# A change to a kernel

A Trainium2 kernel in raw Bass. Each change is traced through the code before it is run; then its result is given, and at the end why.

## The inputs

From the reference program:

~~~python
kernel_name = 'mk_xattn_ffn_d1_seqx_r2_837a37'
~~~

The reference program's inputs, by name, type and shape:

~~~text
x: float32 [4, 1024, 1024]
ctx_1024: float32 [4, 1024, 512]
L0_xattn_in_proj_w: float32 [1024, 512]
L0_xattn_conv_w: float32 [1024, 4]
L0_xattn_conv_b: float32 [1024]
L0_xattn_x_proj_w: float32 [64, 1024]
L0_xattn_dt_proj_w: float32 [1024, 32]
L0_xattn_dt_proj_b: float32 [1024]
L0_xattn_A_log: float32 [1024, 16]
L0_xattn_D: float32 [1024]
L0_ffn_switch_w: float32 [8, 1048576]
L0_ffn_switch_b: float32 [8]
L0_ffn_w1: float32 [8, 64, 64]
L0_ffn_b1: float32 [8, 64]
L0_ffn_w2: float32 [8, 64, 64]
L0_ffn_b2: float32 [8, 64]
L0_ffn_w3: float32 [1024, 1024]
L0_ffn_b3: float32 [1024]
~~~

## The kernel

This version passes the check below. Parts that the changes do not touch are left out, as marked.

~~~python
from contextlib import ExitStack
import concourse.bass as bass
from concourse import mybir
F32 = mybir.dt.float32
U32 = mybir.dt.uint32
ALU = mybir.AluOpType
ACT = mybir.ActivationFunctionType
AX = mybir.AxisListType
P = 128
NB, L, DI, DM = 4, 1024, 1024, 512
T = 512
TH = L // T
TB = T // P
J = DI // P
N = 16
DR = 32
DC = 4
E = 8
HD = 64
DK = DM // P
EPS = 1e-5
PAIRS = N // 2
HL = DC - 1
SD = 128
SWL = DI // SD
QD = 512
NQ = DI // QD
RA = 4
RH = 3
SLOTS = PAIRS
STEPS = TH * J
ALL = NB * STEPS
AHEAD = 10
UR = 10
POOLED = ()
NV = N - len(POOLED)
# ... lines 37 to 42 stand in the diff
def pooled(n):
    return n % 2 == 1 and n // 2 in POOLED
VEC = [n for n in range(N) if not pooled(n)]
class Schedule:
    def __init__(self):
        self.slots = [[[] for _ in range(STEPS * SLOTS if b < NB else TAIL)] for b in range(NB + 1)]
        rows = []
        for b in range(NB):
            self.scan(b, rows)
        for b in range(1, NB):
            self.forward(b, rows)
        for b in range(NB):
# ... lines 55 to 67 stand in the diff
                for what, *args in slot:
                    for name, bank in self.banks(b, what, args):
                        self.use[(b, *name)] = (bank, uses[bank])
                        uses[bank] += 1
    def add(self, b, t, *what):
        self.slots[b][t].append(what)
    def scan(self, b, rows):
        for st in range(STEPS):
            t, g = SLOTS * st, STEPS * b + st
            if st % J == J - 1 and 0 < g < ALL - AHEAD + 1:
                self.add(b, t, "in_proj", st - 1)
            if g + 1 < ALL:
                self.add(b, t + 1 + conv_slot(st), "v", st)
            self.add(b, t + 4, "zT", st)
            if st % J == J - 2 and g + J < ALL:
                self.add(b, t + 6, "x_proj", st // J)
                self.add(b, t + 7, "x_proj_end", st // J)
            if g + AHEAD < ALL and st % J != J - 2:
                self.add(b, t + 6, "in_proj", st)
# ... lines 87 to 218 left out
def build(nc, x, ctxT, w_inT, conv_w, conv_b, x_projT, dt_projT, dt_b, A_log, D, sw, sw_b,
# ... lines 220 to 222 left out
    with ExitStack() as ctx:
        def sb(name, shape, dt=F32):
            return ctx.enter_context(nc.sbuf_tensor(name, shape, dt))
        counts = []
        def sem(name, start=0):
            s = ctx.enter_context(nc.semaphore(name))
            counts.append((s, 1 + start))
            return s
# ... lines 231 to 235 left out
        xpw = sb("xpw", [P, J, DR + 2 * N])
        dtw = sb("dtw", [P, DI])
        cw = sb("cw", [P, J, DC])
        cb = sb("cb", [P, J])
        Dv = sb("Dv", [P, J])
        Av = sb("Av", [P, J * N])
        b1c = sb("b1c", [P, E])
        b2c = sb("b2c", [P, E])
        b3c = sb("b3c", [P, J])
        swb = sb("swb", [P, E])
        ctxs = sb("ctxs", [P, DK, T])
        win = sb("win", [P, 2, DK, P])
# ... lines 248 to 253 left out
        Bb = sb("Bb", [P, N, T])
        Cb = sb("Cb", [P, N, T])
# ... lines 256 to 265 left out
        mv1 = sb("mv1", [P, J, 2])
# ... lines 267 to 269 left out
        bst = sb("bst", [P, 2, 6])
# ... lines 271 to 279 left out
        w1s = sb("w1s", [P, 2, HD])
        w2s = sb("w2s", [P, HD])
        b1s = sb("b1s", [P, 1])
        b2s = sb("b2s", [P, 1])
        xT = sb("xT", [P, J, T])
        hs = sb("hs", [P, 2, T])
        w3h = sb("w3h", [P, J, QD])
        res = sb("res", [P, 2, QD])
        bcs = dtw[P - 2 * N:P, 0:T]
        w12 = hs[:].rearrange("p i (e f) -> p i e f", e=E)
# ... lines 290 to 295 stand in the diff
        tail_rows = [ctxs[:].rearrange("p (r k) t -> p r (k t)", r=2)[:, i] for i in range(2)] \
            + [Bb[:, 0:8, :].rearrange("p (r n) t -> p r (n t)", r=4)[:, i] for i in range(4)]
        hs_tail = sww[:, 1].rearrange("p e d -> p (e d)").rearrange("p (i t) -> p i t", i=2)
        w3_tail = Cb[:, 0:J, :]
        xT_tail = u[:, UR - J:UR, :]
        wt = sww[:, 0].rearrange("p e s -> p (e s)")[:, 0:E * HD].rearrange("p (e f) -> p e f", e=E)
        dense = ctx.enter_context(nc.psum_tensor("dense", [P, 8, T], F32))
# ... lines 303 to 309 stand in the diff
        bc_loaded = [sem(f"bc_loaded{q}") for q in range(PAIRS)]
        xz_loaded = sem("xz_loaded")
        xt_loaded = sem("xt_loaded")
# ... lines 313 to 326 left out
        a_ready = sem("a_ready")
        evac = [sem(f"evac{s}") for s in range(8)]
        xin_done = sem("xin_done", start=1)
# ... lines 330 to 335 left out
        u_done = sem("u_done")
# ... lines 337 to 354 left out
        ln1_step = sem("ln1_step")
        ln1_rs = sem("ln1_rs")
        ln1_done = sem("ln1_done")
        row_free = [sem(f"row_free{p}") for p in (0, 1)]
# ... lines 359 to 368 left out
        sel_step = sem("sel_step")
        renorm_done = sem("renorm_done")
        tr_done = sem("tr_done")
# ... lines 372 to 378 stand in the diff
        nc.all_engine_barrier()
        block = ctx.enter_context(nc.Block())
        def turns(slot):
# ... lines 382 to 386 left out
        def count(b, *name):
            return PLAN.use[(b, *name)][1]
        def last_step(b, st, what):
            return count(b, what, st - 1) + 1 if st else count(b - 1, what, STEPS - 1) + 1
# ... lines 391 to 438 left out
        def _(sync):
            e = sync
            def load_row(p, src):
                e.dma_start(row[:, p, :], src.rearrange("o p d -> p (o d)")).then_inc(row_loaded[p], 16)
            def load_win(G, j):
                e.dma_start(win[:, G % 2], w_inT[j]) \
                    .then_inc(win_loaded[G % 2], 16)
            def load_ctx(b, th):
                e.dma_start(ctxs[:], ctxT[b:b + 1, :, th * T:(th + 1) * T]
                            .rearrange("o (k p) t -> p (o k) t", p=P)).then_inc(ctx_loaded, 16)
            def load_bc(c, q):
                for i, dst in ((0, Bb), (N, Cb)):
                    e.dma_start(dst[:, 2 * q:2 * q + 2, :], bc_d[c:c + 1, i + 2 * q:i + 2 * q + 2, :]
                                .rearrange("o n t -> (o n) t").partition_broadcast(P)).then_inc(bc_loaded[q], 16)
            def load_xz(b, th, j):
# ... lines 454 to 498 stand in the diff
                    e.wait_ge(row_free[i % 2], 1 + ln1_fills(i - 2))
                if what == "logits":
                    e.wait_ge(sw_used, 1 + sw_index(b, k, SWL - 1) + 1)
                    if k >= TB:
                        e.wait_ge(tr_done, 1 + 2 * turn_index(b, 0, k - TB) + 2)
                if what == "turn":
                    e.wait_ge(tr_done, 1 + 2 * turn_index(b, 1, k) + 2)
            def load_x1(dst, done, b, k):
                e.wait_ge(x1_stored, 1 + 16 * (STEPS * (b + 1) if k >= TB else STEPS * b + J))
                e.dma_start(dst, x1_d[b:b + 1, k * P:(k + 1) * P, :].rearrange("o p d -> p (o d)")).then_inc(done, 16)
# ... lines 509 to 515 left out
            def slot(b, t):
# ... lines 517 to 523 left out
                if b < NB:
                    th, j = divmod(st, J)
                    if q == 5 and g + AHEAD + 1 < ALL:
                        e.wait_ge(xin_done, 1 + g + AHEAD + 1)
                        load_win(g + AHEAD + 1, (g + AHEAD + 1) % J)
                    more = c + 1 < NB * TH
                    if q == 0 and j == J - 1 and more:
                        e.wait_ge(evac[S], 1 + count(b, "x_proj", th) + 1)
# ... lines 532 to 536 left out
                    if q == 6:
                        e.wait_ge(x1_stored, 1 + 16 * g)
                        e.dma_start(xt[:], x[b:b + 1, th * T:(th + 1) * T, j * P:(j + 1) * P]
                                    .rearrange("o (k p) e -> p (o k) e", p=P)).then_inc(xt_loaded, 16)
                    if q == 7 and g + 1 < ALL:
                        e.wait_ge(zT_done, 1 + g + 1)
                        load_xz(*chunk_block(g + 1))
                    if q == 7 and j == J - 3 and b + 1 < NB:
                        e.wait_ge(xin_done, 1 + g + AHEAD + 2)
                        load_ctx(b + 1, th)
# ... lines 547 to 553 stand in the diff
                        else:
                            load_x1(row[:, i % 2, :], row_loaded[i % 2], logit_batch(b, k) if a[0] == "logits" else b - 1, k)
                    elif what == "tail_row":
                        k = a[0]
                        if k >= 2:
                            e.wait_ge(duB_done, 1 + vec_index(ALL - 1, 2 * (k - 1)))
                            e.wait_ge(duB_s_done, 1 + pool_index(ALL - 1, 2 * (k - 1)))
                        load_x1(tail_rows[k], tail_row_loaded[k], NB - 1, TB + 2 + k if k < 2 else k - 2)
                    elif what == "sw_load":
                        k, i = a
                        m = SWL * (k % TB) + i
                        ring = RING_B if k < TB else RING_A if b < NB else RING_T
                        if m >= ring:
                            e.wait_ge(sw_used, 1 + sw_index(b, k, i) - ring + 1)
                        elif k < TB:
                            if b:
                                e.wait_ge(sel_step, 1 + 9 * b)
                        elif m < RING_B:
                            e.wait_ge(sw_used, 1 + sw_index(b, TB, 0))
                        elif b < NB and m == RING_B:
# ... lines 574 to 576 left out
                        elif m < RING_B + 4 + PAIRS:
                            e.wait_ge(prod_done, 1 + 1 + PAIRS * (ALL - 1) + m - RING_B - 4 + 1)
                        else:
                            n = N // 2 + 2 * (m - RING_B - 4 - PAIRS + 1)
                            e.wait_ge(duB_done, 1 + vec_index(ALL - 1, n))
                            e.wait_ge(duB_s_done, 1 + pool_index(ALL - 1, n))
                        dst, done, _ = sw_tile(b, k, i)
                        e.dma_start(dst, sw[k * P:(k + 1) * P, i]).then_inc(done, 16)
# ... lines 585 to 593 left out
                    elif what == "w3_load":
# ... lines 595 to 599 left out
                        dst, done, _ = w3_of(b, uu, dh, c)
# ... lines 601 to 609 left out
                    elif what == "tile_out":
                        uu, dh, k = a
                        n = part_index(b, uu, dh, k, 0) // W3C
                        lo = half(uu) * T + k * P
                        e.wait_ge(evac[bank_of(b, "tile", uu, dh, k)], 1 + count(b, "tile", uu, dh, k) + 1)
# ... lines 615 to 620 left out
        def _(pool):
# ... lines 622 to 624 left out
            e.affine_select(out=ident[:], in_=ident[:], compare_op=ALU.not_equal, fill=1.0, base=0,
                            pattern=[[-1, P]], channel_multiplier=1).then_inc(ident_step, 1)
            e.wait_ge(masks, 1 + MASKS)
            def ln1_rstd(b):
# ... lines 629 to 635 stand in the diff
                e.tensor_copy(cw9[:, :, i, i:HL], cw[:, :, 0:HL - i]).then_inc(edge_step, 1)
            e.wait_ge(edge_step, 1 + 1 + HL)
            def edges(b):
                n = 3 * b + 1 + HL
                e.wait_ge(halo_done, 1 + J * (b + 1))
                e.wait_ge(col_done, 1 + J * b)
                e.tensor_tensor(edge9[:], cw9[:], halo[:].unsqueeze(2).broadcast_to([P, J, HL, HL]), ALU.mult) \
# ... lines 643 to 648 left out
                e.tensor_tensor(edge[:], edge[:], cb[:].unsqueeze(2).broadcast_to([P, J, HL]), ALU.add) \
                    .then_inc(edge_done, 1)
            def du_of(g, delta_ready):
                e.wait_ge(evac[S], delta_ready)
                e.wait_ge(du_done, 1 + g)
                e.tensor_tensor(du_s[:], delta[:, g % 2, :], u[:, g % UR, :], ALU.mult).then_inc(du_s_done, 1)
                e.wait_ge(du_s_done, 1 + g + 1)
            def times_b(g, q):
# ... lines 657 to 660 left out
                    e.wait_ge(h_done, 1 + scan_of_pooled(i - 2) + 1)
                e.tensor_tensor(duB_s[:, i % 2, :], du_s[:], Bb[:, n, :], ALU.mult).then_inc(duB_s_done, 1)
            def scan_of_pooled(i):
                g, k = divmod(i, len(POOLED))
# ... lines 665 to 671 stand in the diff
            def slot(b, t):
                st, q = divmod(t, SLOTS)
                g, c = STEPS * b + st, TH * b + st // J
                if late(b, t, 3):
# ... lines 676 to 678 left out
                if b < NB:
                    th, j = divmod(st, J)
                    s = 2 * (q % RH)
                    e.wait_ge(h_done, 1 + N * g + 2 * q + 2)
                    if th == 0:
                        e.tensor_copy(state[:, j * N + 2 * q:j * N + 2 * q + 2], h[:, s:s + 2, T - 1]) \
# ... lines 685 to 689 left out
                    e.tensor_tensor(h[:, s:s + 2, :], h[:, s:s + 2, :], Cb[:, 2 * q:2 * q + 2, :],
                                    ALU.mult).then_inc(prod_done, 1)
# ... lines 692 to 698 left out
                for what, *a in PLAN.slots[b][t]:
                    if what == "rstd":
# ... lines 701 to 708 left out
                        e.tensor_tensor(nm2[:, p, k:k + 1], mv[:, 2:3], r2[:, p, k:k + 1], ALU.mult).then_inc(nm_done, 1)
# ... lines 710 to 713 left out
        def _(pe):
            e = pe
            def in_proj(loads, par, bank, wait):
                e.wait_ge(win_loaded[par], 1 + 16 * loads)
                e.wait_ge(evac[bank], 1 + wait)
                for k in range(DK):
                    mm = e.matmul(dense[:, bank, :], win[:, par, k, :], ctxs[:, k, :],
                                  start=(k == 0), stop=(k == DK - 1))
                mm.then_inc(xin_done, 1)
            def x_proj(c, th, wait):
                e.wait_ge(u_done, 1 + J * (c + 1))
                e.wait_ge(evac[S], 1 + wait)
                x_proj_part(c, range(J // 2))
            def x_proj_part(c, blocks):
                for k in blocks:
                    mm = e.matmul(dense[0:DR + 2 * N, S, :], xpw[:, k, :], u[:, (J * c + k) % UR, :],
                                  start=(k == 0), stop=(k == J - 1))
                    if k == J - 1:
                        mm.then_inc(xdbl_done, 1)
            def before_softplus(c, j, wait):
                e.wait_ge(dtrows_done, 1 + c + 1)
                e.wait_ge(evac[S], 1 + wait)
                e.matmul(dense[:, S, :], dtw[0:DR + 1, j * P:(j + 1) * P], dtaug[:], start=True, stop=True) \
                    .then_inc(v_done, 1)
            def sum_pair(g, q):
                e.wait_ge(prod_done, 1 + 1 + PAIRS * g + q + 1)
                for i in (0, 1):
                    for k in range(TB):
                        mm = e.matmul(yT[:, k, :], h[:, 2 * (q % RH) + i, k * P:(k + 1) * P], ident[:],
# ... lines 743 to 760 stand in the diff
                th, j = divmod(st, J)
                for what, *a in PLAN.slots[b][t]:
                    name = (what, *a)
                    if what == "logit_sum":
                        e.wait_ge(lgr_done, 1 + 2 * b)
                        e.wait_ge(evac[F0], 1 + count(b, *name))
                        for k in (0, 1):
                            mm = e.matmul(dense[:, F0, 0:E], ones[:], lgr[:, k, :], start=(k == 0), stop=(k == 1))
                        mm.then_inc(lg_done, 1)
                    elif what == "turn":
                        uu, k, i = a
                        bank = bank_of(b, *name)
                        if uu == 0:
                            e.wait_ge(norm_done, 1 + f_index(b - 1, TB + k) + 1)
                            rows = row_of(b, "logits", TB + k)[0]
                        else:
                            e.wait_ge(renorm_done, 1 + TB * (b - 1) + k + 1)
                            rows = row_of(b, "turn", k)[0]
                        e.wait_ge(evac[bank], 1 + count(b, *name))
                        for n in range(J // 2):
                            d = (J // 2) * i + n
                            mm = e.transpose(dense[:, bank, n * P:(n + 1) * P], rows[:, d * P:(d + 1) * P], ident[:])
                        mm.then_inc(tr_done, 1)
                    elif what == "hidden":
                        uu, hp = a
                        if hp == 0:
                            e.wait_ge(sel_step, 1 + 9 * b)
                            for i in (0, 1):
                                last = ("turn", uu, TB - 1, i)
                                e.wait_ge(evac[bank_of(b, *last)], 1 + count(b, *last) + 1)
                        for i in (0, 1):
                            bank = bank_of(b, *name, i)
                            e.wait_ge(evac[bank], 1 + count(b, *name, i))
                            e.matmul(dense[:, bank, :], w1s[HD * i:HD * i + HD].rearrange("p k f -> p (k f)"),
                                     xT_of(b, uu)[HD * i:HD * i + HD, hp, :], start=True, stop=True).then_inc(hid_done, 1)
                    elif what == "expert_out":
                        uu, hp = a
                        bank = bank_of(b, *name)
                        for i in (0, 1):
                            made = ("hidden", uu, hp, i)
                            e.wait_ge(evac[bank_of(b, *made)], 1 + count(b, *made) + 1)
                        e.wait_ge(evac[bank], 1 + count(b, *name))
                        for i in (0, 1):
                            mm = e.matmul(dense[HD * i:HD * i + HD, bank, :], w2s[:], hs_of(b, hp)[:, i, :],
                                          start=True, stop=True)
                        mm.then_inc(o_done, 1)
                    elif what == "in_proj":
# ... lines 808 to 814 stand in the diff
                        x_proj_part(c + 1, range(J // 2, J))
                    elif what == "zT":
                        e.wait_ge(zn_done, 1 + g + 1)
                        e.wait_ge(evac[S], 1 + count(b, *name))
                        for k in range(TB):
                            mm = e.transpose(dense[:, S, k * P:(k + 1) * P], xz[:, k * P:(k + 1) * P], ident[:])
                        mm.then_inc(zT_done, 1)
                    elif what == "v":
                        bo, th2, j2 = chunk_block(g + 1)
                        before_softplus(TH * bo + th2, j2, count(b, *name))
# ... lines 825 to 836 left out
                for what, *a in PLAN.slots[b][t]:
                    if what == "logit":
# ... lines 839 to 843 left out
                        if first:
                            e.wait_ge(evac[F2], 1 + count(b, "logits", k // TB))
                        weights, loaded, value = sw_tile(b, k, i)
                        e.wait_ge(loaded, value)
                        rows = row_of(b, "logits", k)[0]
                        for n in range(SD // 32):
                            lo = i * SD + 32 * n
                            mm = e.matmul(dense[32 * n:32 * n + 32, F2, 0:32 * E], rows[:, lo:lo + 32],
                                          weights[:, :, 32 * n:32 * n + 32],
                                          start=first, stop=(k % TB == TB - 1 and i == SWL - 1))
                        mm.then_inc(sw_used, 1)
                    elif what == "tile":
                        uu, dh, k, part = a
                        bank = bank_of(b, "tile", uu, dh, k)
                        w3, loaded, value = w3_of(b, uu, dh, part)
                        if part == 0:
                            if dh == 0 and k == 0:
                                last = ("expert_out", uu, J - 1)
                                e.wait_ge(evac[bank_of(b, *last)], 1 + count(b, *last) + 1)
                            e.wait_ge(evac[bank], 1 + count(b, "tile", uu, dh, k))
                            for n in range(QD // P):
                                column = QD // P * dh + n
                                e.matmul(dense[:, bank, n * P:(n + 1) * P], b3c[:, column:column + 1].broadcast_to([P, P]),
                                         ident[:], is_transpose=True, start=(n == 0), stop=False, skip_group_check=True)
                        e.wait_ge(loaded, value)
                        for d in range(J // W3C * part, J // W3C * (part + 1)):
                            mm = e.matmul(dense[:, bank, :], xT_of(b, uu)[:, d, k * P:(k + 1) * P], w3[:, d, :],
                                          start=False, stop=(d == J - 1), skip_group_check=True)
                        mm.then_inc(part_done, 1)
            turns(slot)
# ... lines 874 to 884 stand in the diff
                    e.activation(u[:, G % UR, :], dense[:, bank, :], ACT.Identity, scale=cw[:, j, HL:DC],
                                 bias=cb[:, j:j + 1]).then_inc(first_tap, 1)
                else:
                    if j == 0:
                        e.wait_ge(edge_done, 1 + batch + 1)
                    for i in range(HL):
                        a = e.activation(u[:, G % UR, i:i + 1], dense[:, bank, i:i + 1], ACT.Identity,
                                         scale=cw[:, j, HL:DC], bias=edge[:, j, i:i + 1])
                    a.then_inc(col_done, 1)
                    e.activation(u[:, G % UR, HL:T], dense[:, bank, HL:T], ACT.Identity, scale=cw[:, j, HL:DC],
                                 bias=cb[:, j:j + 1]).then_inc(first_tap, 1)
            def silu_u(G, bank, evacs):
                e.wait_ge(evac[bank], 1 + evacs)
                e.activation(u[:, G % UR, :], u[:, G % UR, :], ACT.Silu).then_inc(u_done, 1)
            def split_rows(c):
                e.wait_ge(xdbl_done, 1 + c + 1)
                e.wait_ge(bc_stored, 1 + 16 * c)
                e.copy(dtaug[0:DR], dense[0:DR, S, :]).then_inc(dtrows_done, 1)
                e.copy(bcs, dense[DR:DR + 2 * N, S, :]).then_inc(evac[S], 1)
            def softplus_a(g, p):
                e.wait_ge(v_done, 1 + g + 1)
                e.activation(delta[:, p, :], dense[:, S, :], ACT.Abs).then_inc(sp_step, 1)
                e.wait_ge(sp_step, 1 + 3 * g + 1)
                e.activation(delta[:, p, :], delta[:, p, :], ACT.Exp, scale=-1.0).then_inc(sp_step, 1)
# ... lines 909 to 912 left out
                e.wait_ge(du_s_done, 1 + g + 1)
                e.wait_ge(duB_done, 1 + NV * g)
                e.copy(du[:], du_s[:]).then_inc(du_done, 1)
# ... lines 916 to 930 stand in the diff
                st, q = divmod(t, SLOTS)
                g, c = STEPS * b + st, TH * b + st // J
                G = g - 1 + AHEAD
                if b < NB and late(b, t, 0) and st % J == J - 1 and c + 1 < NB * TH:
                    split_rows(c + 1)
                if b < NB and late(b, t, conv_slot(st)) and G < ALL:
                    e.wait_ge(du_s_done, 1 + g)
                    tap_one(G, S, *chunk_block(G))
                if b < NB:
                    th, j = divmod(st, J)
# ... lines 941 to 947 stand in the diff
                            dst = dense[:, M1, :]
                        else:
                            i = vec_index(g, n)
                            if i >= RA:
                                e.wait_ge(h_done, 1 + N * ((i - RA) // NV) + VEC[(i - RA) % NV] + 1)
                            dst = dA[:, i % RA, :]
                        e.activation(dst, delta[:, st % 2, :], ACT.Exp,
                                     scale=Av[:, j * N + n:j * N + n + 1]).then_inc(dA_done, 1)
# ... lines 956 to 961 left out
                    if q == SLOTS - 1 and g + 1 < ALL:
                        copy_du(g + 1)
                    if q == 4 and g + 1 < ALL:
                        e.wait_ge(du_s_done, 1 + g)
                        softplus_a(g + 1, (st + 1) % 2)
# ... lines 967 to 973 stand in the diff
                            .then_inc(evac[S], 1)
                        exp_ln_table()
                for what, *a in PLAN.slots[b][t]:
                    if what == "norm":
                        k = a[0]
                        lb = logit_batch(b, k)
                        rows = row_of(b, "logits", k)[0]
                        e.wait_ge(nm_done, 1 + f_index(lb, k) + 1)
                        e.activation(rows, rows, ACT.Identity, scale=r2[:, lb % 2, k:k + 1],
                                     bias=nm2[:, lb % 2, k:k + 1]).then_inc(norm_done, 1)
                    elif what == "pexp":
                        e.wait_ge(route_step, 1 + 5 * (b - 1) + 2)
                        e.activation(rt[:, 1, :], rt[:, 0, :], ACT.Exp, bias=rt[:, 6, 0:1],
                                     accum_out=rt[:, 6, 1:2]).then_inc(pexp_done, 1)
                    elif what == "renorm":
                        k = a[0]
                        rows, loaded, value = row_of(b, "turn", k)
                        e.wait_ge(loaded, value)
                        e.activation(rows, rows, ACT.Identity, scale=r2[:, (b - 1) % 2, k:k + 1],
                                     bias=nm2[:, (b - 1) % 2, k:k + 1]).then_inc(renorm_done, 1)
                    elif what == "turned":
                        uu, k, i = a
                        bank = bank_of(b, "turn", *a)
# ... lines 997 to 1001 left out
                        e.copy(xT_of(b, uu)[:, (J // 2) * i:(J // 2) * (i + 1), k * P:(k + 1) * P],
                               dense[:, bank, :].rearrange("p (d t) -> p d t", t=P)).then_inc(evac[bank], 1)
                    elif what == "gelu":
# ... lines 1005 to 1009 left out
                        for i in (0, 1):
                            bank = bank_of(b, "hidden", uu, hp, i)
                            e.wait_ge(hid_done, 1 + 2 * n + i + 1)
                            e.activation(hs_of(b, hp)[:, i, :], dense[:, bank, :], ACT.Gelu, bias=b1s[:]) \
                                .then_inc(evac[bank], 1)
                        if b < NB:
                            exp_ln_table()
            turns(slot)
        @block.vector
        def _(dve):
# ... lines 1020 to 1022 left out
            e.memset(dtaug[DR:DR + 1], 1.0).then_inc(masks, 1)
            for i in range(E):
                e.memset(iota[:, i:i + 1], float(i)).then_inc(set_up, 1)
            e.wait_ge(ident_step, 3)
            e.wait_ge(set_up, 1 + E)
            e.tensor_copy(diag[:], ident[:, 0:32]).then_inc(set_up, 1)
# ... lines 1029 to 1036 stand in the diff
                s = HL - k
                i = e.scalar_tensor_tensor(out=u[:, G % UR, s:T], in0=dense[:, bank, 0:T - s], scalar=cw[:, j, k:k + 1],
                                           in1=u[:, G % UR, s:T], op0=ALU.mult, op1=ALU.add)
                if k:
                    i.then_inc(conv_step, 1)
                else:
                    i.then_inc(evac[bank], 1)
            def ln1_stats(b, k, fill):
                p = fill % 2
                n = 3 * J * b + 3 * k
                e.wait_ge(row_loaded[p], 1 + 16 * (fill // 2 + 1))
                e.bn_stats(bst[:, 0, :], row[:, p, 0:T]).then_inc(ln1_step, 1)
                e.bn_stats(bst[:, 1, :], row[:, p, T:DI]).then_inc(row_free[p], 1)
                e.wait_ge(ln1_step, 1 + n + 1)
                e.wait_ge(row_free[p], 1 + ln1_fills(fill))
                e.bn_aggr(mv1[:, k, :], bst[:].rearrange("p a b -> p (a b)")).then_inc(ln1_step, 1)
                e.wait_ge(ln1_step, 1 + n + 2)
                e.tensor_scalar(mv1[:, k, 1:2], mv1[:, k, 1:2], EPS, None, ALU.add).then_inc(ln1_step, 1)
                e.wait_ge(ln1_step, 1 + n + 3)
            def ln1_shift(b):
                e.wait_ge(ln1_rs, 1 + b + 1)
                e.scalar_tensor_tensor(out=nm1[:], in0=mv1[:, :, 0], scalar=-1.0, in1=r1[:], op0=ALU.mult,
                                       op1=ALU.mult).then_inc(ln1_done, 1)
                e.wait_ge(ln1_done, 1 + b + 1)
            def softplus_c(g, p, waits):
                e.wait_ge(sp_step, 1 + 3 * g + 3)
# ... lines 1063 to 1080 stand in the diff
                    e.tensor_tensor(szT[:], yT[:], szT[:], ALU.mult).then_inc(yg_done, 1)
                for what, *a in PLAN.slots[b][t]:
                    if what == "stats":
                        k = a[0]
                        f = f_index(logit_batch(b, k), k)
                        rows, loaded, value = row_of(b, "logits", k)
                        e.wait_ge(loaded, value)
                        for i in (0, 1):
                            e.bn_stats(bst[:, i, :], rows[:, i * T:(i + 1) * T]).then_inc(mv_step, 1)
                        e.wait_ge(mv_step, 1 + 5 * f + 2)
                        e.wait_ge(nm_done, 1 + f)
                        e.bn_aggr(mv[:, 0:2], bst[:].rearrange("p a b -> p (a b)")).then_inc(mv_step, 1)
                        e.wait_ge(mv_step, 1 + 5 * f + 3)
                        e.tensor_scalar(mv[:, 1:2], mv[:, 1:2], EPS, None, ALU.add).then_inc(mv_step, 1)
                        e.tensor_scalar(mv[:, 2:3], mv[:, 0:1], -1.0, None, ALU.mult).then_inc(mv_step, 1)
                    elif what == "diagonal":
                        grp = a[0]
                        before = count(b, "logits", grp)
                        e.wait_ge(sw_used, 1 + sw_index(b, TB * grp + TB - 1, SWL - 1) + 1)
                        e.tensor_tensor(lgm[:], dense[:, F2, 0:32 * E].rearrange("p (e i) -> p e i", i=32),
                                        diag[:].unsqueeze(1).broadcast_to([P, E, 32]), ALU.mult) \
                            .then_inc(evac[F2], 1)
                        e.wait_ge(evac[F2], 1 + before + 1)
# ... lines 1104 to 1109 left out
                    elif what == "out_add":
                        uu, hp = a
                        bank = bank_of(b, "expert_out", uu, hp)
                        xo = xT_of(b, uu)
                        e.wait_ge(o_done, 1 + 2 * J * (b - 1) + J * uu + hp + 1)
                        e.scalar_tensor_tensor(out=xo[:, hp, :], in0=dense[:, bank, :], scalar=b2s[:], in1=xo[:, hp, :],
                                               op0=ALU.add, op1=ALU.add).then_inc(evac[bank], 1)
                    elif what == "tile_out":
                        uu, dh, k = a
                        bank = bank_of(b, "tile", uu, dh, k)
# ... lines 1120 to 1122 left out
                        e.tensor_tensor(res[:, n % 2], dense[:, bank, :], res[:, n % 2], ALU.add) \
                            .then_inc(evac[bank], 1)
# ... lines 1125 to 1130 left out
                def times_b(g, n):
                    e.wait_ge(du_done, 1 + g + 1)
                    if N * g + n >= 2:
                        e.wait_ge(h_done, 1 + N * g + n - 1)
                    e.tensor_tensor(duB[:, n % 2, :], du[:], Bb[:, n, :], ALU.mult).then_inc(duB_done, 1)
# ... lines 1136 to 1145 left out
                for n in (2 * q, 2 * q + 1):
# ... lines 1147 to 1153 left out
                    e.wait_ge(dA_done, 1 + N * g + n + 1)
# ... lines 1155 to 1177 left out
            def route1(b, before):
                r = 5 * (b - 1)
                e.wait_ge(lg_done, 1 + b)
                e.tensor_tensor(rt[:, 0, :], dense[:, F0, 0:E], swb[:], ALU.add).then_inc(evac[F0], 1)
                e.wait_ge(evac[F0], 1 + before + 1)
                e.max(rt[:, 4, :], rt[:, 0, :]).then_inc(route_step, 1)
                e.wait_ge(route_step, 1 + r + 1)
                e.tensor_scalar(rt[:, 6, 0:1], rt[:, 4, 0:1], -1.0, None, ALU.mult).then_inc(route_step, 1)
            def route2(b):
# ... lines 1187 to 1190 left out
                e.tensor_scalar(rt[:, 2, :], rt[:, 1, :], rt[:, 6, 2:3], None, ALU.mult).then_inc(route_step, 1)
# ... lines 1192 to 1198 left out
                for i in (0, 1):
# ... lines 1200 to 1203 left out
                    e.tensor_scalar(hot[lo:lo + HD, 3, :], iota[lo:lo + HD], rt[lo:lo + HD, 5, i:i + 1],
                                    rt[lo:lo + HD, 3, i:i + 1], ALU.is_equal, ALU.mult).then_inc(top_step, 1)
                e.wait_ge(top_step, 1 + 9 * (b - 1) + 8)
                e.tensor_scalar(rt[:, 4, :], hot[:, 0, :], rt[:, 3, 0:1], None, ALU.mult).then_inc(top_step, 1)
                e.wait_ge(top_step, 1 + 9 * (b - 1) + 9)
                e.scalar_tensor_tensor(out=rt[:, 4, :], in0=hot[:, 1, :], scalar=rt[:, 3, 1:2], in1=rt[:, 4, :],
                                       op0=ALU.mult, op1=ALU.add).then_inc(sel_step, 1)
# ... lines 1211 to 1264 left out
~~~

## The check

Each version is built for the chip and then run in the instruction-level simulator with its race detector on. The run must end, and the outputs must be finite and agree with the reference within bounds. A version can fail by a data race, a semaphore race, a deadlock, NaN or inf, wrong values, a read of memory that it has not written, or a refusal by the build. The simulator fills memory that was never written with NaN and refuses most reads of bytes that still belong to an earlier tile.

## Change 1, to the kernel above

~~~diff
--- before.py
+++ after.py
@@ -37,6 +37,7 @@
 TAIL = 240
 W3C = 4
 RING_A, RING_B, RING_T = 8, 3, 19
+FIRST_S = 2
 S, F0, F1, F2, YT, DU, M0, M1 = 0, 1, 2, 3, 4, 5, 6, 7
 def conv_slot(st):
     return 2 if st % J == J - 1 else 1
@@ -55,13 +56,13 @@
             self.logits(b, rows, list(range(TB)), [80, 83, 95, 103], [83, 91, 99, 109], [8, 8, 8, 12], RING_B)
             self.add(b, 127, "diagonal", 0)
         self.tail(rows)
-        self.ring = [(-1, "ln1", k) for k in range(J)]
+        self.ring = []
         self.fill = {}
         for b, t, *what in sorted(rows, key=lambda r: (r[0], r[1])):
             self.fill[(b, *what)] = len(self.ring)
             self.ring.append((b, *what))
             self.slots[b][t].insert(0, ("row_load", *what))
-        uses = [AHEAD // 2 + 2, AHEAD // 2, 0, 0, 0, 0, 0, 0]
+        uses = [FIRST_S + 1, 2, 2, 1, 1, 1, 1, 1]
         self.use = {}
         for b in range(NB + 1):
             for slot in self.slots[b]:
@@ -290,6 +291,9 @@
         def sw_tiles(a, n):
             flat = a.rearrange("p a b -> p (a b)").rearrange("p (n e d) -> p n e d", n=n, e=E)
             return [flat[:, k] for k in range(n)]
+        first_win = [Bb[:, G, :].rearrange("p (k m) -> p k m", k=DK) for G in range(J)]
+        first_ctx = Bb[:, J:J + DK, :]
+        first_rows = [Cb[:, 2 * k:2 * k + 2, :].rearrange("p r t -> p (r t)") for k in range(J)]
         ring_b = [sww[:, i] for i in range(RING_B)]
         ring_a = [*ring_b, *sw_tiles(hs[:], 1), *sw_tiles(w3h[:], 4)]
         ring_t = [*ring_b, *sw_tiles(w3h[:], 4), *sw_tiles(Cb[:], 8), *sw_tiles(Bb[:, 8:16, :], 4)]
@@ -303,7 +307,12 @@
         yT = dense[:, YT, :].rearrange("p (k e) -> p k e", k=TB)
         du = dense[:, DU, :]
         duB = dense[:, M0:M1 + 1, :]
+        conv_loaded = sem("conv_loaded")
         const_loaded = sem("const_loaded")
+        first_win_loaded = [sem(f"first_win_loaded{G}") for G in range(J)]
+        first_ctx_loaded = sem("first_ctx_loaded")
+        first_row_loaded = [sem(f"first_row_loaded{k}") for k in range(J)]
+        first_row_read = sem("first_row_read")
         ctx_loaded = sem("ctx_loaded")
         win_loaded = [sem(f"win_loaded{p}") for p in (0, 1)]
         bc_stored = sem("bc_stored")
@@ -372,7 +381,7 @@
         hid_done = sem("hid_done")
         o_done = sem("o_done")
         part_done = sem("part_done")
-        CONSTS = 13
+        CONSTS = 11
         MASKS = 3
         for s_, start in counts:
             nc.sync.sem_inc(s_, start)
@@ -454,45 +463,29 @@
                 e.dma_start(xz[:], x[b:b + 1, j * P:(j + 1) * P, th * T:(th + 1) * T]
                             .rearrange("o e t -> (o e) t")).then_inc(xz_loaded, 16)
             load_ctx(0, 0)
-            load_win(0, 0)
-            load_win(1, 1)
+            e.dma_start(first_win[0], w_inT[0]).then_inc(first_win_loaded[0], 16)
             with nc.allow_non_contiguous_dma(reason="small weights, once"):
-                for dst, src in (
-                    (cw[:], conv_w.rearrange("(j p) k -> p j k", p=P)),
-                    (cb[:], conv_b.rearrange("(j p) -> p j", p=P)),
-                    (xpw[:], x_projT.rearrange("(j p) k -> p j k", p=P)),
-                    (Dv[:], D.rearrange("(j p) -> p j", p=P)),
-                    (Av[:].rearrange("p (j n) -> p j n", n=N), A_log.rearrange("(j p) n -> p j n", p=P)),
-                    (b1c[0:HD], b1.rearrange("e f -> f e")),
-                    (b1c[HD:P], b1.rearrange("e f -> f e")),
-                    (b2c[0:HD], b2.rearrange("e d -> d e")),
-                    (b2c[HD:P], b2.rearrange("e d -> d e")),
-                    (swb[:], sw_b.partition_broadcast(P)),
-                    (b3c[:], b3.rearrange("(j p) -> p j", p=P)),
-                    (dtw[0:DR], dt_projT),
-                    (dtw[DR:DR + 1], dt_b),
-                ):
-                    e.dma_start(dst, src).then_inc(const_loaded, 16)
-            for G in range(2, AHEAD + 1):
-                if G <= J and G >= 1:
-                    k = G - 2
-                    if k >= 2:
-                        e.wait_ge(row_free[k % 2], 1 + k // 2)
-                    load_row(k % 2, x[0:1, k * P:(k + 1) * P, :])
-                e.wait_ge(xin_done, 1 + G)
-                load_win(G, G % J)
-                if G == J:
-                    e.wait_ge(xin_done, 1 + J + 1)
-                    load_ctx(0, 1)
-            e.wait_ge(evac[S], 1 + J // 2 + 1)
+                e.dma_start(cw[:], conv_w.rearrange("(j p) k -> p j k", p=P)).then_inc(conv_loaded, 16)
+                e.dma_start(cb[:], conv_b.rearrange("(j p) -> p j", p=P)).then_inc(conv_loaded, 16)
+            for k in range(J):
+                if k:
+                    e.dma_start(first_win[k], w_inT[k]).then_inc(first_win_loaded[k], 16)
+                e.dma_start(first_rows[k], x[0:1, k * P:(k + 1) * P, :].rearrange("o p d -> p (o d)")) \
+                    .then_inc(first_row_loaded[k], 16)
+            e.dma_start(first_ctx, ctxT[0:1, :, T:L].rearrange("o (k p) t -> p (o k) t", p=P)).then_inc(first_ctx_loaded, 16)
+            load_win(J, 0)
+            load_win(J + 1, 1)
+            load_xz(0, 0, 0)
+            e.wait_ge(xin_done, 1 + J + 1)
+            load_ctx(0, 1)
+            e.wait_ge(evac[S], 1 + FIRST_S)
             e.dma_start(bc_d[0], bcs).then_inc(bc_stored, 16)
             e.wait_ge(bc_stored, 1 + 16)
+            e.wait_ge(xin_done, 1 + 1 + AHEAD)
             for q in range(PAIRS):
+                e.wait_ge(first_row_read, 1 + q + 1)
                 load_bc(0, q)
-            load_xz(0, 0, 0)
-            for k in range(J - 1, J):
-                e.wait_ge(row_free[k % 2], 1 + k // 2)
-                load_row(k % 2, x[0:1, k * P:(k + 1) * P, :])
+            load_win(AHEAD, AHEAD % J)
             def row_unused(i):
                 b, what, k = PLAN.ring[i - 2]
                 if what == "ln1":
@@ -547,7 +540,8 @@
                 for what, *a in PLAN.slots[b][t]:
                     if what == "row_load":
                         i = PLAN.fill[(b, *a)]
-                        row_unused(i)
+                        if i >= 2:
+                            row_unused(i)
                         k = a[1]
                         if a[0] == "ln1":
                             load_row(i % 2, x[b + 1:b + 2, k * P:(k + 1) * P, :])
@@ -629,7 +623,7 @@
                 e.wait_ge(ln1_step, 1 + 3 * J * (b + 1))
                 e.wait_ge(zn_done, 1 + STEPS * b)
                 e.tensor_tensor(r1[:], mv1[:, :, 1], minus_half[:, 0:1].broadcast_to([P, J]), ALU.pow).then_inc(ln1_rs, 1)
-            e.wait_ge(const_loaded, 1 + 16 * CONSTS)
+            e.wait_ge(conv_loaded, 1 + 32)
             e.memset(cw9[:], 0.0).then_inc(edge_step, 1)
             e.wait_ge(edge_step, 1 + 1)
             for i in range(HL):
@@ -665,7 +659,7 @@
                 return N * g + 2 * POOLED[k] + 1
             edges(0)
             ln1_rstd(0)
-            du_of(0, 1 + AHEAD // 2 + 2)
+            du_of(0, 1 + FIRST_S + 1)
             for q in (0, 1):
                 if q in POOLED:
                     times_b(0, q)
@@ -743,18 +737,34 @@
                                       is_transpose=True, start=False, stop=(q == PAIRS - 1 and i == 1),
                                       skip_group_check=True)
                 mm.then_inc(prod_summed, 1)
+            def first_in_proj(G, bank, weights, rows):
+                for k in range(DK):
+                    mm = e.matmul(dense[:, bank, :], weights[:, k, :], rows[:, k, :], start=(k == 0), stop=(k == DK - 1))
+                mm.then_inc(xin_done, 1)
+            def first_x_proj(k):
+                if k == 0:
+                    e.wait_ge(const_loaded, 1 + 16 * CONSTS)
+                    e.wait_ge(evac[S], 1 + 1)
+                e.wait_ge(u_done, 1 + k + 1)
+                x_proj_part(0, (k,))
             e.wait_ge(ctx_loaded, 1 + 16)
             for G in range(J):
-                in_proj(G // 2 + 1, G % 2, G % 2, G // 2)
-            e.wait_ge(const_loaded, 1 + 16 * CONSTS)
+                e.wait_ge(first_win_loaded[G], 1 + 16)
+                first_in_proj(G, G, first_win[G], ctxs)
+                if G >= 2:
+                    first_x_proj(G - 2)
+            first_x_proj(J - 2)
+            e.wait_ge(first_ctx_loaded, 1 + 16)
+            e.wait_ge(win_loaded[0], 1 + 16)
+            e.wait_ge(evac[F0], 1 + 1)
+            first_in_proj(J, F0, win[:, 0], first_ctx)
+            first_x_proj(J - 1)
             e.wait_ge(masks, 1 + MASKS)
             e.wait_ge(ident_step, 3)
-            x_proj(0, 0, J // 2)
-            x_proj_part(0, range(J // 2, J))
-            e.wait_ge(ctx_loaded, 1 + 32)
-            for G in range(J, AHEAD):
-                in_proj(G // 2 + 1, G % 2, G % 2, G // 2 + (1 - G % 2))
-            before_softplus(0, 0, AHEAD // 2 + 1)
+            before_softplus(0, 0, FIRST_S)
+            e.wait_ge(win_loaded[1], 1 + 16)
+            e.wait_ge(evac[F1], 1 + 1)
+            first_in_proj(J + 1, F1, win[:, 1], first_ctx)
             def slot(b, t):
                 st, q = divmod(t, SLOTS)
                 g, c = STEPS * b + st, TH * b + st // J
@@ -808,7 +818,7 @@
                         G = STEPS * b + a[0] + AHEAD
                         if G % J == 0:
                             e.wait_ge(ctx_loaded, 1 + 16 * (G // J + 1))
-                        in_proj(G // 2 + 1, G % 2, S, count(b, *name))
+                        in_proj((G - J) // 2 + 1, G % 2, S, count(b, *name))
                     elif what == "x_proj":
                         x_proj(c + 1, 1 - th, count(b, *name))
                     elif what == "x_proj_end":
@@ -874,11 +884,25 @@
         @block.scalar
         def _(act):
             e = act
-            e.wait_ge(const_loaded, 1 + 16 * CONSTS)
-            e.activation(Av[:], Av[:], ACT.Exp).then_inc(a_ready, 1)
+            with nc.allow_non_contiguous_dma(reason="small weights, once"):
+                for dst, src in (
+                    (Av[:].rearrange("p (j n) -> p j n", n=N), A_log.rearrange("(j p) n -> p j n", p=P)),
+                    (xpw[:], x_projT.rearrange("(j p) k -> p j k", p=P)),
+                    (dtw[0:DR], dt_projT),
+                    (dtw[DR:DR + 1], dt_b),
+                    (Dv[:], D.rearrange("(j p) -> p j", p=P)),
+                    (b1c[0:HD], b1.rearrange("e f -> f e")),
+                    (b1c[HD:P], b1.rearrange("e f -> f e")),
+                    (b2c[0:HD], b2.rearrange("e d -> d e")),
+                    (b2c[HD:P], b2.rearrange("e d -> d e")),
+                    (b3c[:], b3.rearrange("(j p) -> p j", p=P)),
+                    (swb[:], sw_b.partition_broadcast(P)),
+                ):
+                    e.dma_start(dst, src).then_inc(const_loaded, 16)
+            e.wait_ge(conv_loaded, 1 + 32)
             def tap_one(G, bank, batch, th, j):
                 e.wait_ge(xin_done, 1 + 1 + G + 1)
-                e.wait_ge(u_done, 1 + G)
+                e.wait_ge(u_done, 1 + min(G, J) if G < AHEAD else 1 + G)
                 if th == 0:
                     e.wait_ge(edge_done, 1 + batch)
                     e.copy(halo[:, j, :], dense[:, bank, T - HL:T]).then_inc(halo_done, 1)
@@ -916,15 +940,17 @@
             def exp_ln_table():
                 e.preload_act_table_set("natural_log_exp_and_others")
             for G in range(J):
-                tap_one(G, G % 2, 0, 0, G)
-                silu_u(G, G % 2, G // 2 + 1)
+                tap_one(G, G, 0, 0, G)
+                silu_u(G, G, 1)
+            tap_one(J, F0, 0, 1, 0)
             split_rows(0)
-            for G in range(J, AHEAD):
-                tap_one(G, G % 2, 0, 1, G - J)
-                silu_u(G, G % 2, G // 2 + 1 + (1 - G % 2))
+            exp_ln_table()
+            e.wait_ge(const_loaded, 1 + 16 * CONSTS)
+            e.activation(Av[:], Av[:], ACT.Exp).then_inc(a_ready, 1)
             e.wait_ge(masks, 1 + MASKS)
             softplus_a(0, 0)
             softplus_b(0, 0)
+            tap_one(J + 1, F1, 0, 1, 1)
             copy_du(0)
             e.wait_ge(a_ready, 3)
             def slot(b, t):
@@ -941,7 +967,7 @@
                     if q == 0:
                         e.wait_ge(prod_summed, 1 + PAIRS * g + 1)
                         e.activation(uD[:], u[:, g % UR, :], ACT.Copy, scale=Dv[:, j:j + 1]).then_inc(uD_done, 1)
-                        e.wait_ge(evac[S], 1 + (last_step(b, st, "v") if g else AHEAD // 2 + 2))
+                        e.wait_ge(evac[S], 1 + (last_step(b, st, "v") if g else FIRST_S + 1))
                     for n in (2 * q, 2 * q + 1):
                         if pooled(n):
                             e.wait_ge(h_done, 1 + max(N * g + n - 1, 0))
@@ -967,7 +993,10 @@
                         softplus_b(g + 1, (st + 1) % 2)
                     if q == 6:
                         e.wait_ge(x1_done, 1 + g)
-                        if g and G < ALL:
+                        if g == 0:
+                            silu_u(J, F0, 2)
+                            silu_u(J + 1, F1, 2)
+                        elif G < ALL:
                             silu_u(G, S, last_step(b, st, "in_proj"))
                         e.wait_ge(zT_done, 1 + g + 1)
                         e.activation(szT[:].rearrange("p k e -> p (k e)"), dense[:, S, :], ACT.Silu) \
@@ -1029,8 +1058,6 @@
             for i in range(1, 4):
                 e.wait_ge(set_up, 1 + E + i)
                 e.tensor_tensor(diag[:], diag[:], ident[:, 32 * i:32 * i + 32], ALU.add).then_inc(set_up, 1)
-            e.wait_ge(a_ready, 2)
-            e.tensor_scalar(Av[:], Av[:], -1.0, None, ALU.mult).then_inc(a_ready, 1)
             def tap(G, k, j, bank):
                 n = DC - 2 - k
                 e.wait_ge(conv_step, 1 + 2 * G + n)
@@ -1063,18 +1090,34 @@
                 e.scalar_tensor_tensor(out=delta[:, p, :], in0=dense[:, S, :], scalar=0.0, in1=delta[:, p, :],
                                        op0=ALU.max, op1=ALU.add).then_inc(evac[S], 1)
                 e.wait_ge(evac[S], 1 + waits + 1)
-            for G in range(AHEAD):
+            def first_ln1_stats(k):
+                e.wait_ge(first_row_loaded[k], 1 + 16)
+                e.bn_stats(bst[:, 0, :], first_rows[k][:, 0:T]).then_inc(ln1_step, 1)
+                e.bn_stats(bst[:, 1, :], first_rows[k][:, T:DI]).then_inc(first_row_read, 1)
+                e.wait_ge(ln1_step, 1 + 3 * k + 1)
+                e.wait_ge(first_row_read, 1 + k + 1)
+                e.bn_aggr(mv1[:, k, :], bst[:].rearrange("p a b -> p (a b)")).then_inc(ln1_step, 1)
+                e.wait_ge(ln1_step, 1 + 3 * k + 2)
+                e.tensor_scalar(mv1[:, k, 1:2], mv1[:, k, 1:2], EPS, None, ALU.add).then_inc(ln1_step, 1)
+                e.wait_ge(ln1_step, 1 + 3 * k + 3)
+            def first_conv(G, bank):
                 e.wait_ge(first_tap, 1 + G + 1)
                 for k in (2, 1, 0):
-                    tap(G, k, G % J, G % 2)
-                if G >= 2:
-                    ln1_stats(0, G - 2, G - 2)
-            ln1_shift(0)
-            softplus_c(0, 0, AHEAD // 2 + 1)
+                    tap(G, k, G % J, bank)
+            for G in range(J):
+                first_conv(G, G)
+                first_ln1_stats(G)
+            first_conv(J, F0)
+            e.wait_ge(a_ready, 2)
+            e.tensor_scalar(Av[:], Av[:], -1.0, None, ALU.mult).then_inc(a_ready, 1)
+            softplus_c(0, 0, FIRST_S)
+            first_conv(J + 1, F1)
             def slot(b, t):
                 st, q = divmod(t, SLOTS)
                 g, c = STEPS * b + st, TH * b + st // J
                 th, j = divmod(st, J)
+                if b == 0 and t == 1:
+                    ln1_shift(0)
                 if late(b, t, 2):
                     e.wait_ge(evac[S], 1 + last_step(b, st, "zT"))
                     e.wait_ge(prod_summed, 1 + PAIRS + PAIRS * g)
~~~

### Trace

1. Hunks in order.
 - Plan: `FIRST_S = 2`; `self.ring = []`; initial `uses` becomes `[3,2,2,1,1,1,1,1]`.
 - New views `first_win` (Bb rows 0–7), `first_ctx` (Bb rows 8–11), `first_rows` (all Cb, two rows each).
 - New semaphores `conv_loaded`, `first_win_loaded`, `first_ctx_loaded`, `first_row_loaded`, `first_row_read`; `CONSTS` is 11.
 - Sync: new prologue loads; `row_unused` guarded by `i >= 2`.
 - Pool: waits `conv_loaded`; `du_of` count changes.
 - PE: prologue over eight banks, interleaved x_proj; the win count becomes `(G - J) // 2 + 1`.
 - Scalar: issues the const DMAs, defers silu of G=8,9 to g=0, q=6; Av Exp moves.
 - Vector: `first_ln1_stats`, `first_conv`; Av negation and `ln1_shift` move.

2. Plan counts. Do the starting uses match real evacuations? Bank S: tap k=0 of G=0, the `bcs` copy in `split_rows(0)`, then `softplus_c(0)`: 3. F0: G=1 and G=8, 2. F1: G=2 and G=9, 2. Banks 3–7: one each. The list agrees. `before_softplus(0, 0, FIRST_S)` waits for 1+2, after `bcs` is copied. `du_of(0, 1 + FIRST_S + 1)` waits for 4, after softplus. Sync's `evac[S], 1 + FIRST_S` covers the `bcs` copy before the store. All close.

3. Shapes and first writers. `first_win[G]` is [P,4,128], as `win[:, i]` is. `first_ctx` is [P,4,512]. `first_rows[k]` is [P,1024]. PE waits `first_win_loaded[G] ≥ 17`, `first_ctx_loaded ≥ 17`; the vector engine waits `first_row_loaded[k] ≥ 17`. Every load has its own semaphore. No space is added.

4. Reuse of Bb and Cb. Can `load_bc(0, q)` overwrite live weights? It follows `xin_done, 1 + 1 + AHEAD` = 12. `xin_done` starts at 2, so 12 means all ten projections are done, the last readers of `first_win` and `first_ctx`. Cb rows 2q, 2q+1 are `first_rows[q]`; sync waits `first_row_read ≥ q+2`, raised by the second bn_stats of row q, behind the first on the strict FIFO vector queue. Closed for q=0, 3 and 7.

5. Window buffers. `load_win(8,0)` brings `win_loaded[0]` to 17 and `load_win(9,1)` brings `win_loaded[1]` to 17, as the prologue PE waits ask. `load_win(10,2)` gives 33, after all ten projections; `in_proj` for G=10 asks `1 + 16*((10-8)//2+1)` = 33. G=11 asks 33 on parity 1, loaded at g=0, q=5 after `xin_done` 12. Closed.

6. The ctx buffer. `load_ctx(0,0)` fills `ctxs` for G=0–7, with PE waiting `ctx_loaded ≥ 17`. `e.wait_ge(xin_done, 1 + J + 1)` = 10 means eight projections are done, so `load_ctx(0, 1)` does not overwrite a live read. G=8 and G=9 use `first_ctx`. Who next reads `ctxs`? `("in_proj", 0)` at b=0, t=6, with G = 0+0+10 = 10.

7. Does PE wait for that second load? The removed prologue had `e.wait_ge(ctx_loaded, 1 + 32)`; the new one has only `1 + 16`. In the slot the wait is under `if G % J == 0:`; 10 % 8 = 2, so it is skipped for G=10, and likewise for 11 to 15. The first remaining later wait is at G=16, for `1 + 16*3` = 49. `in_proj` itself waits only `win_loaded[par]` and `evac[bank]`, then reads `ctxs[:, k, :]`.

8. Could another edge stand in? After `load_ctx(0, 1)` sync waits on `evac[S]`, `bc_stored`, `xin_done` and `first_row_read`; none is raised by that load. `load_win(10)` is issued later on the same queue, and its `win_loaded[0]` of 33 is what PE sees. The Trainium skill's page on DMA bandwidth and descriptors says completion is not FIFO per issuing engine, and that a later DMA's full semaphore does not show an earlier one's data has landed. The `bc_loaded` and xz loads give no more than that. So the DMA write of `ctxs` and the PE read at G=10 are unordered. At G=15 the same holds, and `load_ctx(1, 0)` at st=5 waits only `xin_done`, so its write is not ordered behind the second load's either.

9. Would timing hide it? The load is issued after eight projections and G=10 comes in slot 6, so the bytes have probably landed and values may be right. A detector working from orderings still has no edge.

10. Deadlock in the prologue. PE runs G=0,1,2, x_proj(0), G=3 and so on. x_proj(0) needs `const_loaded` 177 (11 DMAs issued on the scalar queue before its first wait), `evac[S] ≥ 2` and `u_done ≥ 2`. Scalar `silu_u(0)` needs vector tap 0, which needs `first_tap`. At the end PE does G=8 (evac[F0] ≥ 2), x_proj(7), then waits `dtrows_done`; scalar does `tap_one(8)` before `split_rows(0)`, and pool's `edges(0)` needs the eight halo copies. Then softplus, G=9, `tap_one(9)`; vector's `softplus_c` precedes `first_conv(9)` and needs nothing from it. No cycle.

11. Deferred silu. `tap_one(9)` waits `u_done` 1+8, reachable. `tap_one(10)` at g=1 waits 1+10; silu of 8 and 9 at g=0, q=6 gives it. Each waits evac 1+2 on F0 or F1, reached by the second conv there.

12. Borrowed banks. Scalar writes DU in `copy_du(0)` after its own `silu_u(5, 5, 1)` wait, hence after the vector read. Vector writes M0/M1 later, behind `du_done`. No pair collides. The initial YT accumulation line is left out; scalar makes `uD` only after waiting on evac[YT].

13. Consts. `conv_loaded` 33 covers cw and cb for scalar and pool; vector taps follow `first_tap`. Scalar waits `const_loaded` before Av Exp; PE waits before xpw and dtw. Closed. `first_ln1_stats` raises `ln1_step` three times per row, reaching 25 as `ln1_rstd(0)` needs. The definition of `ln1_fills` and the z normalisation are left out.

14. Weighing. The prologue's counts, overlays and bank reuse close. One removed wait has no replacement: `ctx_loaded ≥ 33` before G=10 reads `ctxs`. It is absent on every schedule and is met in the first step. The forecast is a data race on `ctxs` between the sync DMA and the PE reads; a pass would need a detector that treats queue order as completion order.

Verdict before the run: it fails with a data race (chance of passing: 19 in 100).

### Result

The version passed the check. It also gave the right result on a Trainium2 chip.

## Why change 1 passed

A near version failed with a data race:

~~~text
PsumBankConflict: PSUM bank conflict (core 0): Activation READ(dense) and the earlier PE WRITE(dense) both use PSUM bank 6, partitions 0-31, and nothing orders them: the earlier instruction is PE instruction #7059 and engine Activation is only synchronized with PE instructions through #7051.
Prior Instruction I-13487 :  PE Matmult wait:S[evac6]>=2 out=[dt.float32@dense_set+3072:[[4096, 128], [1, 512]]] in=[dt.float32@xT_set+1536:[[4096, 64], [1, 512]], dt.float32@w1s_set:[[128, 64], [1, 128]]] start_tensor_calc=True stop_tensor_calc=True tile_size=(64, 128) tile_position=(0, 0)  update:S[hid_done]++1
[cut]
~~~

From that version to this one:

~~~diff
--- before.py
+++ after.py
@@ -63,5 +63,5 @@
             self.ring.append((b, *what))
             self.slots[b][t].insert(0, ("row_load", *what))
-        uses = [FIRST_S + 1, 2, 2, 1, 0, 0, 0, 0]
+        uses = [FIRST_S + 1, 2, 2, 1, 1, 1, 1, 1]
         self.use = {}
         for b in range(NB + 1):
~~~

The easiest place to break was the evacuation bookkeeping. The prologue now uses all eight banks, and `first_conv(G, G)` raises `evac[G]` once for each G from 0 to 7. In bank 6 the semaphore starts at 1 and stands at 2 after the prologue. `uses = [FIRST_S + 1, 2, 2, 1, 1, 1, 1, 1]` counts that release, so the first later use of a bank waits for it, and each use after that waits for the release of the use before. Bank S has three, F0 and F1 two each, banks 3 to 7 one each.

The near version gave banks 4 to 7 a 0. Its PE Matmult writes bank 6 behind `wait:S[evac6]>=2`, which the prologue's conv already meets. It could therefore write while Activation still read the bank's earlier contents; the message reports Activation synchronized with PE only through #7051, against #7059. The Activation instruction is not named; likely it is the "gelu" activation. With 1 the same wait becomes 3. The code's rule decides: starting counts must equal real increments.

The removed `ctx_loaded, 1 + 32` wait is likely covered too. `load_ctx(0, 1)` precedes `load_win(AHEAD, AHEAD % J)` on one queue, and PE waits for `win_loaded[0]` at 33 before G=10.

The trace in hindsight. Step 8 went wrong, and steps 9 and 14 rest on it. It took "a later DMA's full semaphore does not show an earlier one's data has landed" as general. The Trainium skill's DMA page gives a later k = 1 DMA after a k = 16 one as the example, and also says the increment is a strongly ordered write that lands after every earlier write from that SDMA engine. Both loads here have 128 partitions on the SBUF side and, with `o (k p) t -> p (o k) t` putting p outermost for ctx and likely the same for `w_inT[j]`, use all 16 engines. If so, a full `win_loaded` covers the earlier ctx data. Step 8's claim about `load_ctx(1, 0)` falls with it: at g=5 it waits `xin_done` 18, so all sixteen projections, G=10 to 15 included, have finished. The passing version has no such fault. Step 2 did recount `uses` correctly, which is the place the near version broke, and step 14 rightly lists the counts as closed.

To carry over. When a prologue borrows more PSUM banks, recount each bank's starting uses. When a DMA wait is removed, check whether a later full wait on the same queue uses all the engines of the earlier DMA before calling it unordered.
